# A change to a kernel

A Trainium2 kernel in raw Bass. Each change is traced through the code before it is run; then its result is given, and at the end why.

## The inputs

From the reference program:

~~~python
kernel_name = 'mk_xattn_ffn_d2_seqx_r8_77e9d5'
~~~

The reference program's inputs, by name, type and shape:

~~~text
x: float32 [4, 256, 256]
itok_BxS_13_99985: int32 [4, 256]
ctx_2048: float32 [4, 256, 256]
L0_ffn_weight: bfloat16 [256, 256]
L1_xattn_Wq: float32 [256, 256]
L1_xattn_bq: float32 [256]
L1_xattn_Wkv: float32 [256, 512]
L1_xattn_bkv: float32 [512]
L1_xattn_Wp: float32 [256, 256]
L1_xattn_bp: float32 [256]
L1_ffn_weight: float32 [256, 256]
L1_ffn_bias: float32 [256]
~~~

## The kernel

This version passes the check below. Parts that the changes do not touch are left out, as marked.

~~~python
from contextlib import ExitStack
import concourse.bass as bass
from concourse import mybir
P = 128
F32 = mybir.dt.float32
BF16 = mybir.dt.bfloat16
I16 = mybir.dt.int16
I32 = mybir.dt.int32
ALU = mybir.AluOpType
ACT = mybir.ActivationFunctionType
AX = mybir.AxisListType
EPS = 1e-5
ROUND = 1.5 * 2.0 ** 23
E4M3_MAX = 448.0
E4M3_MIN_NORMAL = 2.0 ** -6
E4M3_ROUND = 1.5 * 2.0 ** 20
LN255 = 5.541263545158426
VOCAB = 12500
PARTS = 3
def build(nc, x, tok, ctx_in, w8, wq, bq, wkv, bkv, wp, bp, wt, bt, out):
    T = x.shape[0] * x.shape[1]
    D = x.shape[2]
    NT = T // P
    NK = ctx_in.shape[0] * ctx_in.shape[1]
    KT = NK // P
    E = ctx_in.shape[0]
    C = D // P
    H = 16
    HD = D // H
    NP = H // 2
    PER = VOCAB // E
    SCALE = 1.0 / HD ** 0.5
# ... lines 33 to 37 left out
    with ExitStack() as st:
        def sb(name, shape, dt=F32):
            return st.enter_context(nc.sbuf_tensor(name, shape, dt))
        def sem(name):
            return st.enter_context(nc.semaphore(name))
        xs = sb("xs", [P, NT, D])
# ... lines 44 to 52 left out
        w8_s = sb("w8_s", [P, C, D], BF16)
        wt_s = sb("wt_s", [P, C, D])
        bkv_b = sb("bkv_b", [P, 2 * D])
        bq_b = sb("bq_b", [P, D])
        bp_b = sb("bp_b", [P, D])
        bt_b = sb("bt_b", [P, D])
        identf = sb("identf", [P, P])
        identb = sb("identb", [P, P], BF16)
        onesf = sb("onesf", [P, P])
        half = sb("half", [P, NT])
        kv = sb("kv", [P, KT, 2 * D])
        kmax = sb("kmax", [P, KT, H])
        kscale = sb("kscale", [P, KT, H])
        kinv = sb("kinv", [P, KT, H])
        kq = sb("kq", [P, KT, H, HD])
        krest = sb("krest", [P, KT, H, HD])
        ksplit = sb("ksplit", [P, KT * H, 4, HD], BF16)
        keysT = sb("keysT", [P, H, NK], BF16)
        vmax = sb("vmax", [P, D])
# ... lines 72 to 110 left out
        G = 2
        NG = NT // G
# ... lines 113 to 119 left out
        qscale = sb("qscale", [P, NT, H])
        qinv = sb("qinv", [P, NT, H])
        qint = ksplit[:, :, :, :].rearrange("p (t h) s d -> p t h (s d)", h=H)
        qT = kv[:, :, :].bitcast(BF16).rearrange("p t (j q) -> p t j q", q=P)
        nmax = sb("nmax", [P, 4])
        ebias = sb("ebias", [P, 4])
        qcur = sb("qcur", [P, H])
        prob = sb("prob", [P, 2, NK], I16)
        probT = sb("probT", [P, 2, KT, P], BF16)
        lsum = sb("lsum", [P, NT, H])
        linv = sb("linv", [P, H])
# ... lines 131 to 133 left out
        ps = st.enter_context(nc.psum_tensor("ps", [P, 8, 512], F32))
        Z = ps[:, 0:2, :].rearrange("p a (e d) -> p (a e) d", d=D)
        Y = ps[:, 2:4, :].rearrange("p a (e d) -> p (a e) d", d=D)
        TRB = [4, 5]
        KVB = [6, 7]
        NS = 3
        T_all = ps[:, 6, :].bitcast(BF16)
        PV = ps[:, 7, 0:D]
# ... lines 142 to 145 left out
        consts = sem("consts")
# ... lines 147 to 165 left out
        s_full, bias_ready, exp_done = sem("s_full"), sem("bias_ready"), sem("exp_done")
        t_full, t_used_d, t_used_a, pv_done = sem("t_full"), sem("t_used_d"), sem("t_used_a"), sem("pv_done")
        st3, rstd3, h3_ready = sem("st3"), sem("rstd3"), sem("h3_ready")
        h3T_full, h3T_ready, q_full, qraw_ready = sem("h3T_full"), sem("h3T_ready"), sem("q_full"), sem("qraw_ready")
        qinv_ready, qn_ready, qint_ready = sem("qinv_ready"), sem("qn_ready"), sem("qint_ready")
        qT_full, qT_a, qT_d, qcur_ready = sem("qT_full"), sem("qT_a"), sem("qT_d"), sem("qcur_ready")
        att_ready, attT_full, attT_ready, proj_full = sem("att_ready"), sem("attT_full"), sem("attT_ready"), sem("proj_full")
        st4, rstd4, h4_ready, h4T_full, h4T_ready = sem("st4"), sem("rstd4"), sem("h4_ready"), sem("h4T_full"), sem("h4T_ready")
        tern_full, x3b_ready, x4b_ready, x4_ready = sem("tern_full"), sem("x3b_ready"), sem("x4b_ready"), sem("x4_ready")
        max_ready, keysT2, scaled_wp = sem("max_ready"), sem("keysT2"), sem("scaled_wp")
        stored = sem("stored")
        def dve_moves(u):
            return u % 8 in (0, 2, 4, 6, 7)
        DM = sum(dve_moves(u) for u in range(H))
        AM = H - DM
        def moved(eng, t, u):
            if dve_moves(u):
                eng.wait_ge(t_used_d, t * DM + sum(dve_moves(i) for i in range(u + 1)))
            else:
                eng.wait_ge(t_used_a, t * AM + sum(not dve_moves(i) for i in range(u + 1)))
        def key_bank(j):
            return 6 if j < 4 else 4 + j % 2
        block = st.enter_context(nc.Block())
        @block.sync
        def _(sp):
            for g in range(2):
                sp.dma_start(ctx[:, 4 * g:4 * g + 4, :], ctx_v[:, 4 * g:4 * g + 4, :]).then_inc(ld_ctx[g], 16)
            sp.dma_start(wkv_s[:, :, :], wkv.rearrange("(c p) n -> p c n", p=P)).then_inc(ld_wkv, 16)
            sp.dma_start(w8_s[:, :, :], w8.rearrange("(c p) n -> p c n", p=P)).then_inc(ld_w8, 16)
            sp.dma_start(wt_s[:, :, :], wt.rearrange("(c p) n -> p c n", p=P)).then_inc(ld_wt, 16)
# ... lines 196 to 204 left out
        def _(pool):
            n = [0]
            def step(ins):
                n[0] += 1
                ins.then_inc(pool_done, 1)
                pool.wait_ge(pool_done, n[0])
            g = nc.gpsimd
            g.memset(identf[:, :], 0.0).then_inc(consts, 1)
            g.memset(identb[:, :], 0.0).then_inc(consts, 1)
            g.memset(onesf[:, :], 1.0).then_inc(consts, 1)
            g.memset(half[:, :], -0.5).then_inc(consts, 1)
            pool.wait_ge(consts, 4)
            for m in (identf, identb):
                g.affine_select(out=m[:, :], in_=m[:, :], compare_op=ALU.not_equal, fill=1.0, base=0,
                                pattern=[[-1, P]], channel_multiplier=1).then_inc(idents, 1)
            g.memset(ksplit[:, :, PARTS, :], 0.0).then_inc(consts, 1)
            g.memset(keysT[:, :, :].bitcast(F32), 0.0).then_inc(consts, 1)
            def inverse_root(mean, var, ve, rs, nm, h, signal):
                step(g.tensor_scalar(ve, var, EPS, None, ALU.add))
                step(g.tensor_tensor(rs, ve, h, ALU.pow))
                step(g.tensor_tensor(nm, mean, rs, ALU.mult))
                g.tensor_scalar(nm, nm, -1.0, None, ALU.mult).then_inc(signal, 1)
            pool.wait_ge(stats_ready, 1)
            inverse_root(mv[:, :, 0], mv[:, :, 1], vareps[:, :], rstd[:, :], nmr[:, :], half[:, :], rstd_ready)
            def keys_and_values(s):
                kk = kv[:, :, 0:D].rearrange("p r (h d) -> p r h d", d=HD)
                def wide(a):
                    return a[:, :, :].unsqueeze(3).broadcast_to([P, KT, H, HD])
                if s == 0:
                    pool.wait_ge(kinv_ready, 1)
                    g.tensor_tensor(kq[:, :, :, :], kk, wide(kinv), ALU.mult).then_inc(kn_ready, 1)
                if s == 1:
                    pool.wait_ge(kround, 1)
                    g.tensor_tensor(krest[:, :, :, :], kq[:, :, :, :], wide(kscale), ALU.mult).then_inc(kd_ready, 1)
                k3 = krest[:, :, :, :].rearrange("p r h d -> p (r h) d")
                if s == 2:
                    pool.wait_ge(khi, 1)
                    g.tensor_tensor(k3, k3, ksplit[:, :, 0, :], ALU.subtract).then_inc(krest1, 1)
                if s == 3:
                    pool.wait_ge(kmid, 1)
                    g.tensor_tensor(k3, k3, ksplit[:, :, 1, :], ALU.subtract).then_inc(krest2, 1)
                if s == 4:
                    pool.wait_ge(vinv_ready, 1)
                    g.tensor_tensor(vq[:, :, :], kv[:, :, D:2 * D],
                                    vinv[:, :].unsqueeze(1).broadcast_to([P, KT, D]), ALU.mult).then_inc(vn_ready, 1)
            for s in range(NT):
                if s < 5:
                    keys_and_values(s)
                pool.wait_ge(st2, s + 1)
                inverse_root(mv[:, s, 0:1], mv[:, s, 1:2], vareps[:, s:s + 1], rstd[:, s:s + 1],
                             nmr[:, s:s + 1], half[:, 0:1], rstd2)
            for g8 in range(NG):
                pool.wait_ge(o8_ready, g8 + 1)
                xg = xs[:, G * g8:G * g8 + G, :].rearrange("p t d -> p (t d)")
                g.tensor_tensor(xg, xg, o8[:, g8 % 2, :], ALU.add).then_inc(x2_ready, 1)
            def norms(signal_in, n_in, lo, hi, signal):
                pool.wait_ge(signal_in, n_in)
                inverse_root(mv[:, lo:hi, 0], mv[:, lo:hi, 1], vareps[:, lo:hi], rstd[:, lo:hi],
                             nmr[:, lo:hi], half[:, 0:hi - lo], signal)
            for k in range(2):
                norms(st3, k + 1, k * NT // 2, (k + 1) * NT // 2, rstd3)
            pool.wait_ge(qinv_ready, 1)
            g.tensor_tensor(qraw[:, NT // 2:, :, :], qraw[:, NT // 2:, :, :],
                            qinv[:, NT // 2:, :].unsqueeze(3).broadcast_to([P, NT // 2, H, HD]),
                            ALU.mult).then_inc(qn_ready, 1)
            def exp_bias(t, u):
                i = t * H + u
                pool.wait_ge(max_ready, i + 1)
                if i >= 4:
                    pool.wait_ge(exp_done, i - 3)
                g.tensor_scalar(ebias[:, u % 4:u % 4 + 1], nmax[:, u % 4:u % 4 + 1], qcur[:, u:u + 1],
                                LN255, ALU.mult, ALU.add).then_inc(bias_ready, 1)
            for t in range(NT):
                if t >= 1:
                    pool.wait_ge(bias_ready, t * H)
                step(g.tensor_copy(qcur[:, :], qscale[:, t, :]))
                for u in range(H):
                    exp_bias(t, u)
            pool.wait_ge(ld_b, 48)
            for t in range(NT):
                step(g.tensor_tensor(xs[:, t, :], xs[:, t, :], bp_b[:, :], ALU.add))
            pool.sem_inc(x3b_ready, 1)
            for g2 in range(NG):
                norms(st4, g2 + 1, G * g2, G * g2 + G, rstd4)
                for t in range(G * g2, G * g2 + G):
                    last = g.tensor_tensor(x4[:, t, :], xs[:, t, :], bt_b[:, :], ALU.add)
                last.then_inc(x4b_ready, 1)
        @block.scalar
        def _(act):
            a = nc.scalar
            act.dma_start(xs[:, :, :], x_v).then_inc(ld_x, 16)
            act.dma_start(tokens[:, :], tok_v).then_inc(ld_tok, 16)
            act.dma_start(bkv_b[:, :], bkv.partition_broadcast(P)).then_inc(ld_bkv, 16)
            for g in range(2):
                act.wait_ge(ctxT_full, 2 * g + 2)
                a.copy(ctxT[:, 1, 512 * g:512 * g + 512], ps[:, 2 * g + 1, :]).then_inc(ctxT_a, 1)
            act.wait_ge(rstd_ready, 1)
            for t in range(NT):
                a.activation(hs[:, t, :], xs[:, t, :], ACT.Identity, bias=nmr[:, t:t + 1],
                             scale=rstd[:, t:t + 1]).then_inc(h_ready, 1)
            def copy_hT(t):
                act.wait_ge(hT_full, t + 1)
                if t >= 2:
                    act.wait_ge(z_full, t - 1)
                a.copy(hT[:, t % 2, 0:C, :], ps[:, TRB[0], 0:D].rearrange("p (c q) -> p c q", c=C)).then_inc(hT_ready, 1)
            def copy_guT(t):
                act.wait_ge(guT_full, t + 1)
                if t >= 2:
                    act.wait_ge(y_full, t - 1)
                a.copy(guT[:, t % 2, :, :], ps[:, TRB[1], 0:D].rearrange("p (c q) -> p c q", c=C)).then_inc(guT_ready, 1)
            def second_norm(t):
                act.wait_ge(rstd2, t + 1)
                a.activation(hs[:, t, :], xs[:, t, :], ACT.Identity, bias=nmr[:, t:t + 1],
                             scale=rstd[:, t:t + 1]).then_inc(h2_ready, 1)
            def key_parts(s):
                k3 = krest[:, :, :, :].rearrange("p r h d -> p (r h) d")
                for i, (need, done) in enumerate(((kd_ready, khi), (krest1, kmid), (krest2, klo))):
                    if s == 3 + i:
                        act.wait_ge(need, 1)
                        a.copy(ksplit[:, :, i, :], k3).then_inc(done, 1)
            def copy_keys(j):
                if j == 0:
                    act.wait_ge(consts, 6)
                act.wait_ge(keysT_full, j + 1)
                a.copy(keysT[0:64, 2 * j, :], ps[0:64, key_bank(j), :].bitcast(BF16)).then_inc(keysT_ready, 1)
            copy_hT(0)
            for s in range(NT + 1):
                if s >= 1:
                    copy_guT(s - 1)
                if s + 1 < NT:
                    copy_hT(s + 1)
                if s < NT:
                    act.wait_ge(z_sel, s + 1)
                    if s >= 2:
                        act.wait_ge(gu_ready, s - 1)
                    a.activation(sig[:, s % 2, :], zsel[:, s % 2, :], ACT.Sigmoid).then_inc(sig_ready, 1)
                if s == NT:
# ... lines 342 to 350 left out
            for j in range(4, NP):
                copy_keys(j)
            act.wait_ge(hinv_ready, 1)
            def scale_ft(g):
                if g >= 2:
                    act.wait_ge(h8_ready, g - 1)
                a.activation(ft[:, g % 2, :], hs[:, G * g:G * g + G, :].rearrange("p t d -> p (t d)"), ACT.Copy,
                             scale=hinv[:, 0:1]).then_inc(ft_ready, 1)
            scale_ft(0)
            for g in range(NG):
                if g + 1 < NG:
                    scale_ft(g + 1)
                act.wait_ge(h8T_full, g + 1)
                a.copy(h8T[:, g % 2, :, :].rearrange("p c q -> p (c q)"),
                       ps[:, 6 + g % 2, :].bitcast(BF16)[:, 0:G * D]).then_inc(h8T_ready, 1)
                act.wait_ge(o8_full, g + 1)
                if g >= 2:
                    act.wait_ge(x2_ready, g - 1)
                a.activation(o8[:, g % 2, :], ps[:, g % 2, :], ACT.Copy, scale=sab[:, 0:1]).then_inc(o8_ready, 1)
            def third_norm(t):
                act.wait_ge(rstd3, 1 + t // (NT // 2))
                a.activation(hs[:, t, :], xs[:, t, :], ACT.Identity, bias=nmr[:, t:t + 1],
                             scale=rstd[:, t:t + 1]).then_inc(h3_ready, 1)
            def copy_group(g, full, dst, bank, free_after, signal):
                act.wait_ge(full, g + 1)
                if g >= 2:
                    act.wait_ge(free_after, g - 1)
                a.copy(dst[:, g % 2, :, :].rearrange("p c q -> p (c q)"), ps[:, bank, :]).then_inc(signal, 1)
            for t in range(G):
                third_norm(t)
            for g in range(NG):
                if g + 1 < NG:
                    for t in range(G * (g + 1), G * (g + 2)):
                        third_norm(t)
                copy_group(g, h3T_full, hT, g, q_full, h3T_ready)
            for t in range(0, NT, 2):
                act.wait_ge(qT_full, t + 1)
                a.copy(qT[:, t, :, :].rearrange("p j q -> p (j q)"), ps[:, t, :].bitcast(BF16)).then_inc(qT_a, 1)
            def head_exp(t, u):
                act.wait_ge(bias_ready, t * H + u + 1)
                i = t * H + u
                if i >= 2:
                    act.wait_ge(t_full, i - 1)
                a.activation(prob[:, u % 2, :], ps[:, 2 * (i % NS):2 * (i % NS) + 2, :].rearrange("p a n -> p (a n)"),
                             ACT.Exp, bias=ebias[:, u % 4:u % 4 + 1], scale=qscale[:, t, u:u + 1],
                             accum_out=lsum[:, t, u:u + 1]).then_inc(exp_done, 1)
            def head_move(t, u):
                if not dve_moves(u):
                    i = t * H + u
                    act.wait_ge(t_full, i + 1)
                    if i >= 2:
                        act.wait_ge(pv_done, i - 1)
                    a.copy(probT[:, u % 2, :, :].rearrange("p k q -> p (k q)"),
                           T_all.bitcast(I16)).then_inc(t_used_a, 1)
            for t in range(NT):
                for u in range(H):
                    head_exp(t, u)
                    if u >= 1:
                        head_move(t, u - 1)
                    elif t >= 1:
                        head_move(t - 1, H - 1)
            head_move(NT - 1, H - 1)
            def fourth_norm(t):
                act.wait_ge(rstd4, 1 + t // G)
                a.activation(hs[:, t, :], xs[:, t, :], ACT.Identity, bias=nmr[:, t:t + 1],
                             scale=rstd[:, t:t + 1]).then_inc(h4_ready, 1)
            for g in range(NG):
                copy_group(g, attT_full, attT, g, proj_full, attT_ready)
                if g >= 1:
                    for t in range(G * (g - 1), G * g):
# ... lines 421 to 428 left out
        def _(dve):
            v = nc.vector
            n = [0]
            def step(ins):
                n[0] += 1
                ins.then_inc(dve_done, 1)
                dve.wait_ge(dve_done, n[0])
# ... lines 436 to 465 left out
            def wide_wait():
                wide_uses[0] += 1
                dve.wait_ge(wide_full, wide_uses[0])
            def wide_free(ins):
                ins.then_inc(wide_used, 1)
                dve.wait_ge(wide_used, wide_uses[0])
            def fp8_round(t, e, q, signal):
                step(v.tensor_scalar(e.bitcast(I32), t.bitcast(I32), 0x7F800000, None, ALU.bitwise_and))
                step(v.tensor_scalar(e, e, E4M3_MIN_NORMAL, E4M3_ROUND, ALU.max, ALU.mult))
                step(v.tensor_tensor(t, t, e, ALU.add))
                v.tensor_tensor(q, t, e, ALU.subtract).then_inc(signal, 1)
            def background(s):
# ... lines 478 to 498 left out
                if s == 3:
                    wide_wait()
                    wide_free(v.tensor_reduce(w1[:, 0:1], ps[0:1, 7, 0:P], AX.X, ALU.max))
                    v.tensor_scalar(w1[:, 1:2], w1[:, 0:1], 1.0 / E4M3_MAX, 1e-12, ALU.mult, ALU.max).then_inc(w_ready, 1)
                if s == 4:
                    wide_wait()
# ... lines 505 to 508 left out
                if s == 5:
# ... lines 510 to 512 left out
                    dve.wait_ge(vn_ready, 1)
                    v.tensor_scalar(vals[:, :, :], vq[:, :, :], ROUND, ROUND, ALU.add, ALU.subtract).then_inc(vals_ready, 1)
                if s == 6:
                    dve.wait_ge(ld_wt, 16)
# ... lines 517 to 534 left out
            def largest_h(t):
                dve.wait_ge(h2_ready, t + 1)
                v.tensor_reduce(hmax[:, t:t + 1], hs[:, t, :], AX.X, ALU.max,
                                apply_absolute_value=True).then_inc(hmax_ready, 1)
            def add_experts(t):
                dve.wait_ge(y_full, t + 1)
                for e in range(E):
                    step(v.scalar_tensor_tensor(xs[:, t, :], Y[:, e, :], mask[:, e, t:t + 1], xs[:, t, :],
                                                ALU.mult, ALU.add))
                step(v.bn_stats(stats[:, t, :], xs[:, t, :]))
                v.bn_aggr(mv[:, t, :], stats[:, t, :]).then_inc(st2, 1)
            def copy_keys(j):
                if j == 0:
                    dve.wait_ge(consts, 6)
                dve.wait_ge(keysT_full, j + 1)
                v.tensor_copy(keysT[64:128, 2 * j + 1, :], ps[64:128, key_bank(j), :].bitcast(BF16)).then_inc(keysT2, 1)
            for s in range(NT + 1):
                if s < NT:
                    zs = zsel[:, s % 2, :]
                    dve.wait_ge(z_full, s + 1)
                    step(v.tensor_scalar(zs, Z[:, 0, :], mask[:, 0, s:s + 1], None, ALU.mult))
                    for e in range(1, E):
                        ins = v.scalar_tensor_tensor(zs, Z[:, e, :], mask[:, e, s:s + 1], zs, ALU.mult, ALU.add)
# ... lines 558 to 560 left out
                    dve.wait_ge(z_sel, s + 1)
                    v.tensor_tensor(zz[:, s % 2, :], zs, zs, ALU.mult).then_inc(dve_done, 1)
                    n[0] += 1
                    dve.wait_ge(sig_ready, s + 1)
                    dve.wait_ge(dve_done, n[0])
                    if s >= 2:
                        dve.wait_ge(guT_full, s - 1)
                    v.tensor_tensor(gu[:, s % 2, :], zz[:, s % 2, :], sig[:, s % 2, :], ALU.mult).then_inc(gu_ready, 1)
                if s >= NT - 1:
                    copy_keys(2 * (s - NT + 1))
# ... lines 571 to 582 left out
            dve.wait_ge(hmax_ready, NT)
            v.tensor_reduce(hmax1[:, :], hmax[:, :], AX.X, ALU.max).then_inc(hmax_ready, 1)
            wide_wait()
            wide_free(v.tensor_reduce(h1[:, 0:1], ps[0:1, 7, 0:P], AX.X, ALU.max))
            v.tensor_scalar(h1[:, 1:2], h1[:, 0:1], 1.0 / E4M3_MAX, 1e-12, ALU.mult, ALU.max).then_inc(hmax_ready, 1)
            wide_wait()
            wide_free(v.tensor_copy(hscale[:, :], ps[:, 7, 0:1]))
            v.tensor_tensor(sab[:, :], hscale[:, :], w8scale[:, :], ALU.mult)
            v.reciprocal(hinv[:, :], hscale[:, :]).then_inc(hinv_ready, 1)
            for g0 in range(0, NG, 2):
                pair = (g0, g0 + 1)
# ... lines 594 to 612 left out
            def q_stats(g):
                dve.wait_ge(x2_ready, g + 1)
                for t in range(G * g, G * g + G):
                    v.bn_stats(stats[:, t, :], xs[:, t, :]).then_inc(dve_done, 1)
                n[0] += G
                dve.wait_ge(dve_done, n[0])
                for t in range(G * g, G * g + G):
                    last = v.bn_aggr(mv[:, t, :], stats[:, t, :])
                return last
# ... lines 622 to 627 left out
            for g in range(NG):
                dve.wait_ge(q_full, g + 1)
                v.tensor_tensor(qraw[:, G * g:G * g + G, :, :].rearrange("p t h d -> p t (h d)"),
                                ps[:, 4 + g, :].rearrange("p (t d) -> p t d", d=D), bq_g,
                                ALU.add).then_inc(qraw_ready, 1)
            dve.wait_ge(qraw_ready, NG)
            step(v.tensor_reduce(qmax[:, :, :], qraw[:, :, :, :], AX.X, ALU.max, apply_absolute_value=True))
            step(v.tensor_scalar(qscale[:, :, :], qmax[:, :, :], SCALE / 127.0, 1e-8, ALU.mult, ALU.max))
            step(v.reciprocal(qinv[:, :, :], qscale[:, :, :]))
            v.tensor_scalar(qinv[:, :, :], qinv[:, :, :], SCALE, None, ALU.mult).then_inc(qinv_ready, 1)
            dve.wait_ge(qinv_ready, 1)
            h2 = NT // 2
# ... lines 640 to 645 left out
                for i in range(PARTS):
                    last = v.tensor_scalar(ksplit[:, half_no * h2 * H:(half_no + 1) * h2 * H, i, :],
                                           qraw[:, part, :, :].rearrange("p t h d -> p (t h) d"), ROUND, ROUND,
                                           ALU.add, ALU.subtract)
                last.then_inc(qint_ready, 1)
            for t in range(1, NT, 2):
                dve.wait_ge(qT_full, t + 1)
                v.tensor_copy(qT[:, t, :, :].rearrange("p j q -> p (j q)"), ps[:, t, :].bitcast(BF16)).then_inc(qT_d, 1)
            def head_max(t, u):
                i = t * H + u
                dve.wait_ge(s_full, i + 1)
                if i >= 4:
                    dve.wait_ge(bias_ready, i - 3)
                v.tensor_reduce(nmax[:, u % 4:u % 4 + 1],
                                     ps[:, 2 * (i % NS):2 * (i % NS) + 2, :].rearrange("p a n -> p (a n)"),
                                     AX.X, ALU.max, negate=True).then_inc(max_ready, 1)
            def head_move(t, u):
                if dve_moves(u):
                    i = t * H + u
                    dve.wait_ge(t_full, i + 1)
                    if i >= 2:
                        dve.wait_ge(pv_done, i - 1)
                    v.tensor_copy(probT[:, u % 2, :, :].rearrange("p k q -> p (k q)"),
                                  T_all.bitcast(I16)).then_inc(t_used_d, 1)
            def divide(t):
                dve.wait_ge(exp_done, (t + 1) * H)
                step(v.reciprocal(linv[:, :], lsum[:, t, :]))
                dve.wait_ge(pv_done, (t + 1) * H)
                v.tensor_tensor(att[:, t, :].rearrange("p (h d) -> p h d", d=HD),
                                PV.rearrange("p (h d) -> p h d", d=HD),
                                linv[:, :].unsqueeze(2).broadcast_to([P, H, HD]), ALU.mult).then_inc(att_ready, 1)
            for t in range(NT):
                for u in range(H):
                    head_max(t, u)
                    if u >= 2:
                        head_move(t, u - 2)
                    elif t >= 1:
                        head_move(t - 1, H - 2 + u)
                    if u == 2 and t >= 1:
                        divide(t - 1)
            head_move(NT - 1, H - 2)
            head_move(NT - 1, H - 1)
            divide(NT - 1)
            dve.wait_ge(x3b_ready, 1)
            for g in range(NG):
                dve.wait_ge(proj_full, g + 1)
                xg = xs[:, G * g:G * g + G, :].rearrange("p t d -> p (t d)")
                step(v.tensor_tensor(xg, ps[:, 4 + g, :], xg, ALU.add))
                for t in range(G * g, G * g + G):
                    v.bn_stats(stats[:, t, :], xs[:, t, :]).then_inc(dve_done, 1)
                n[0] += G
                dve.wait_ge(dve_done, n[0])
                for t in range(G * g, G * g + G):
                    last = v.bn_aggr(mv[:, t, :], stats[:, t, :])
                last.then_inc(st4, 1)
            for g in range(NG):
                dve.wait_ge(tern_full, g + 1)
                dve.wait_ge(x4b_ready, g + 1)
                xg = x4[:, G * g:G * g + G, :].rearrange("p t d -> p (t d)")
                v.tensor_tensor(xg, ps[:, 4 + g, :], xg, ALU.add).then_inc(x4_ready, 1)
        @block.tensor
        def _(pe):
# ... lines 708 to 726 left out
            def expert_hT(t):
                pe.wait_ge(h_ready, t + 1)
                if t >= 1:
                    pe.wait_ge(hT_ready, t)
                for c in range(C):
                    last = m.transpose(ps[:, TRB[0], c * P:(c + 1) * P], hs[:, t, c * P:(c + 1) * P], identf[:, :])
                last.then_inc(hT_full, 1)
            def expert_product(bank, lhs, full):
                for b in range(2):
                    for c in range(C):
                        last = m.matmul(ps[:, bank + b, :], lhs[:, c, :], ctxT[:, c, 512 * b:512 * b + 512],
                                        start=(c == 0), stop=(c == C - 1))
                last.then_inc(full, 1)
            def background(s):
# ... lines 741 to 756 left out
                if s == 3:
                    pe.wait_ge(w_ready, 2)
                    pe.wait_ge(wide_used, 3)
                    m.matmul(ps[:, 7, 0:1], onesf[0:1, :], w1[:, 1:2], start=True, stop=True).then_inc(wide_full, 1)
                if s == 4:
                    pe.wait_ge(w_ready, 3)
# ... lines 763 to 770 left out
                    pe.wait_ge(wide_used, 5)
                    for c in range(C):
                        for i in range(C):
                            last = m.transpose(ps[:, 7, i * D + c * P:i * D + (c + 1) * P],
                                               wtern[:, c, i * P:(i + 1) * P], identf[:, :])
                    last.then_inc(wide_full, 1)
            def keys_pair(j):
                if j == 0:
                    pe.wait_ge(klo, 1)
                    pe.wait_ge(consts, 6)
                elif j == 4:
                    pe.wait_ge(hT_ready, NT)
                    pe.wait_ge(guT_ready, NT)
                elif j < 4 or j >= 6:
                    done = j if j < 4 else j - 1
                    pe.wait_ge(keysT_ready, done)
                    pe.wait_ge(keysT2, done)
                for r in range(KT):
                    last = m.transpose(ps[:, key_bank(j), :].bitcast(BF16)[:, r * P:(r + 1) * P], k4[:, r, j, :], identb[:, :])
                last.then_inc(keysT_full, 1)
            k4 = ksplit[:, :, :, :].rearrange("p (r j a) s d -> p r j (a s d)", r=KT, a=2)
            def expert_gu(t):
                pe.wait_ge(gu_ready, t + 1)
                if t >= 1:
                    pe.wait_ge(guT_ready, t)
                for c in range(C):
                    last = m.transpose(ps[:, TRB[1], c * P:(c + 1) * P], gu[:, t % 2, c * P:(c + 1) * P], identf[:, :])
                last.then_inc(guT_full, 1)
# ... lines 799 to 824 left out
            pe.wait_ge(hmax_ready, NT + 2)
            m.matmul(ps[:, 7, 0:1], onesf[0:1, :], h1[:, 1:2], start=True, stop=True).then_inc(wide_full, 1)
            pe.wait_ge(wide_used, 8)
            for g in range(NG):
# ... lines 829 to 847 left out
            def turn_group(g, src, bank, need, full):
                pe.wait_ge(need, G * g + G)
                for t in range(G * g, G * g + G):
                    for c in range(C):
                        k = (t % G) * C + c
                        last = m.transpose(ps[:, bank, k * P:(k + 1) * P], src[:, t, c * P:(c + 1) * P], identf[:, :])
                last.then_inc(full, 1)
            def product_group(g, lhs, w, bank, need, full):
                pe.wait_ge(need, g + 1)
                for i in range(G):
                    for c in range(C):
                        last = m.matmul(ps[:, bank, i * D:(i + 1) * D], lhs[:, g % 2, i * C + c, :], w[:, c, :],
                                        start=(c == 0), stop=(c == C - 1))
                last.then_inc(full, 1)
# ... lines 862 to 865 left out
                    product_group(g - 1, hT, wq_s, 4 + g - 1, h3T_ready, q_full)
            pe.wait_ge(qraw_ready, NG)
            for t in range(NT):
                pe.wait_ge(qint_ready, 1 + t // (NT // 2))
                for j in range(NP):
                    last = m.transpose(ps[:, t, :].bitcast(BF16)[:, j * P:(j + 1) * P],
                                       qint[:, t, 2 * j:2 * j + 2, :].rearrange("p a x -> p (a x)"), identb[:, :])
                last.then_inc(qT_full, 1)
            def scores(t, u):
                i = t * H + u
                if i >= NS:
                    pe.wait_ge(exp_done, i - NS + 1)
                for b in range(2):
                    last = m.matmul(ps[:, 2 * (i % NS) + b, :], qT[:, t, u // 2, :], keysT[:, u, 512 * b:512 * b + 512],
                                    start=True, stop=True)
                last.then_inc(s_full, 1)
            def turn(t, u):
                i = t * H + u
                pe.wait_ge(exp_done, i + 1)
                if i >= 1:
                    moved(pe, *divmod(i - 1, H))
                for k in range(KT):
                    last = m.transpose(T_all[:, k * P:(k + 1) * P], prob[:, u % 2, k * P:(k + 1) * P].bitcast(BF16), identb[:, :])
                last.then_inc(t_full, 1)
            def weigh(t, u):
                moved(pe, t, u)
                if u == 0 and t >= 1:
                    pe.wait_ge(att_ready, t)
                for k in range(KT):
                    last = m.matmul(PV[:, u * HD:(u + 1) * HD], probT[:, u % 2, k, :], vals[:, k, u * HD:(u + 1) * HD],
                                    start=(k == 0), stop=(k == KT - 1))
                last.then_inc(pv_done, 1)
            pe.wait_ge(vals_ready, 1)
            pe.wait_ge(qT_a, NT // 2)
            pe.wait_ge(qT_d, NT // 2)
            for u in range(NS):
                scores(0, u)
            for t in range(NT):
                for u in range(H):
                    turn(t, u)
                    if u + NS < H:
                        scores(t, u + NS)
                    elif t + 1 < NT:
                        scores(t + 1, u + NS - H)
                    if u >= 1:
                        weigh(t, u - 1)
                    elif t >= 1:
                        weigh(t - 1, H - 1)
            weigh(NT - 1, H - 1)
            pe.wait_ge(scaled_wp, 1)
            for g in range(NG + 1):
                if g < NG:
                    turn_group(g, att, g, att_ready, attT_full)
                if g >= 1:
                    product_group(g - 1, attT, wp_s, 4 + g - 1, attT_ready, proj_full)
            for g in range(NG + 1):
                if g < NG:
# ... lines 923 to 928 left out
_NAMES = ["x", "itok_BxS_13_99985", "ctx_2048", "L0_ffn_weight", "L1_xattn_Wq", "L1_xattn_bq", "L1_xattn_Wkv",
          "L1_xattn_bkv", "L1_xattn_Wp", "L1_xattn_bp", "L1_ffn_weight", "L1_ffn_bias"]
def kernel(**inputs):
# ... lines 932 to 936 left out
    for name in _NAMES:
        a = np.ascontiguousarray(inputs[name])
        arrays[f"in_{name}"] = a
        args.append(nc.dram_tensor(f"in_{name}", a.shape, mybir.dt.from_np(a.dtype), kind="ExternalInput").ap())
    shape = inputs["x"].shape
    out = nc.dram_tensor("out_0", shape, mybir.dt.float32, kind="ExternalOutput").ap()
# ... lines 943 to 946 left out
~~~

## The check

Each version is built for the chip and then run in the instruction-level simulator with its race detector on. The run must end, and the outputs must be finite and agree with the reference within bounds. A version can fail by a data race, a semaphore race, a deadlock, NaN or inf, wrong values, a read of memory that it has not written, or a refusal by the build. The simulator fills memory that was never written with NaN and refuses most reads of bytes that still belong to an earlier tile.

## Change 1, to the kernel above

~~~diff
--- before.py
+++ after.py
@@ -59,6 +59,7 @@
         identf = sb("identf", [P, P])
         identb = sb("identb", [P, P], BF16)
         onesf = sb("onesf", [P, P])
+        ln255 = sb("ln255", [P, 1])
         half = sb("half", [P, NT])
         kv = sb("kv", [P, KT, 2 * D])
         kmax = sb("kmax", [P, KT, H])
@@ -172,6 +173,7 @@
         att_ready, attT_full, attT_ready, proj_full = sem("att_ready"), sem("attT_full"), sem("attT_ready"), sem("proj_full")
         st4, rstd4, h4_ready, h4T_full, h4T_ready = sem("st4"), sem("rstd4"), sem("h4_ready"), sem("h4T_full"), sem("h4T_ready")
         tern_full, x3b_ready, x4b_ready, x4_ready = sem("tern_full"), sem("x3b_ready"), sem("x4b_ready"), sem("x4_ready")
+        linv_ready, scaled_max = sem("linv_ready"), sem("scaled_max")
         max_ready, keysT2, scaled_wp = sem("max_ready"), sem("keysT2"), sem("scaled_wp")
         stored = sem("stored")
         def dve_moves(u):
@@ -183,6 +185,29 @@
                 eng.wait_ge(t_used_d, t * DM + sum(dve_moves(i) for i in range(u + 1)))
             else:
                 eng.wait_ge(t_used_a, t * AM + sum(not dve_moves(i) for i in range(u + 1)))
+        S_BUF = [u % NS for u in range(H - 1)] + [1]
+        def last_user(u):
+            d = 1
+            while S_BUF[(u - d) % H] != S_BUF[u]:
+                d += 1
+            return d
+        SCORES_AT = {}
+        for u in range(H):
+            at = u - min(last_user(u), NS)
+            SCORES_AT.setdefault(at % H, []).append((u, at < 0))
+        def before(t, u, d=1):
+            return (t, u - d) if u >= d else (t - 1, u - d + H)
+        def count(t, u):
+            return t * H + (u + 1)
+        def first_tile(t):
+            return isinstance(t, int) and t == 0
+        def score_bank(u):
+            return ps[:, 2 * S_BUF[u]:2 * S_BUF[u] + 2, :].rearrange("p a n -> p (a n)")
+        def tiles(engine, body):
+            body(0)
+            with engine.Fori(1, NT - 1) as t:
+                body(t)
+            body(NT - 1)
         def key_bank(j):
             return 6 if j < 4 else 4 + j % 2
         block = st.enter_context(nc.Block())
@@ -213,7 +238,8 @@
             g.memset(identb[:, :], 0.0).then_inc(consts, 1)
             g.memset(onesf[:, :], 1.0).then_inc(consts, 1)
             g.memset(half[:, :], -0.5).then_inc(consts, 1)
-            pool.wait_ge(consts, 4)
+            g.memset(ln255[:, :], LN255).then_inc(consts, 1)
+            pool.wait_ge(consts, 5)
             for m in (identf, identb):
                 g.affine_select(out=m[:, :], in_=m[:, :], compare_op=ALU.not_equal, fill=1.0, base=0,
                                 pattern=[[-1, P]], channel_multiplier=1).then_inc(idents, 1)
@@ -268,22 +294,25 @@
                             qinv[:, NT // 2:, :].unsqueeze(3).broadcast_to([P, NT // 2, H, HD]),
                             ALU.mult).then_inc(qn_ready, 1)
             def exp_bias(t, u):
-                i = t * H + u
-                pool.wait_ge(max_ready, i + 1)
-                if i >= 4:
-                    pool.wait_ge(exp_done, i - 3)
-                g.tensor_scalar(ebias[:, u % 4:u % 4 + 1], nmax[:, u % 4:u % 4 + 1], qcur[:, u:u + 1],
-                                LN255, ALU.mult, ALU.add).then_inc(bias_ready, 1)
-            for t in range(NT):
-                if t >= 1:
+                pool.wait_ge(max_ready, count(t, u))
+                if not (first_tile(t) and u < 4):
+                    pool.wait_ge(exp_done, count(*before(t, u, 4)))
+                slot = slice(u % 4, u % 4 + 1)
+                g.tensor_tensor(ebias[:, slot], nmax[:, slot], qcur[:, u:u + 1], ALU.mult).then_inc(scaled_max, 1)
+                pool.wait_ge(scaled_max, count(t, u))
+                g.tensor_tensor(ebias[:, slot], ebias[:, slot], ln255[:, 0:1], ALU.add).then_inc(bias_ready, 1)
+            def attention(t):
+                if not first_tile(t):
                     pool.wait_ge(bias_ready, t * H)
-                step(g.tensor_copy(qcur[:, :], qscale[:, t, :]))
+                g.tensor_copy(qcur[:, :], qscale[:, t, :]).then_inc(qcur_ready, 1)
+                pool.wait_ge(qcur_ready, t + 1)
                 for u in range(H):
                     exp_bias(t, u)
+                    if u == H // 2:
+                        g.tensor_tensor(xs[:, t, :], xs[:, t, :], bp_b[:, :], ALU.add).then_inc(x3b_ready, 1)
             pool.wait_ge(ld_b, 48)
-            for t in range(NT):
-                step(g.tensor_tensor(xs[:, t, :], xs[:, t, :], bp_b[:, :], ALU.add))
-            pool.sem_inc(x3b_ready, 1)
+            pool.wait_ge(h3_ready, NT)
+            tiles(pool, attention)
             for g2 in range(NG):
                 norms(st4, g2 + 1, G * g2, G * g2 + G, rstd4)
                 for t in range(G * g2, G * g2 + G):
@@ -324,7 +353,7 @@
                         a.copy(ksplit[:, :, i, :], k3).then_inc(done, 1)
             def copy_keys(j):
                 if j == 0:
-                    act.wait_ge(consts, 6)
+                    act.wait_ge(consts, 7)
                 act.wait_ge(keysT_full, j + 1)
                 a.copy(keysT[0:64, 2 * j, :], ps[0:64, key_bank(j), :].bitcast(BF16)).then_inc(keysT_ready, 1)
             copy_hT(0)
@@ -387,28 +416,24 @@
                 act.wait_ge(qT_full, t + 1)
                 a.copy(qT[:, t, :, :].rearrange("p j q -> p (j q)"), ps[:, t, :].bitcast(BF16)).then_inc(qT_a, 1)
             def head_exp(t, u):
-                act.wait_ge(bias_ready, t * H + u + 1)
-                i = t * H + u
-                if i >= 2:
-                    act.wait_ge(t_full, i - 1)
-                a.activation(prob[:, u % 2, :], ps[:, 2 * (i % NS):2 * (i % NS) + 2, :].rearrange("p a n -> p (a n)"),
-                             ACT.Exp, bias=ebias[:, u % 4:u % 4 + 1], scale=qscale[:, t, u:u + 1],
-                             accum_out=lsum[:, t, u:u + 1]).then_inc(exp_done, 1)
+                act.wait_ge(bias_ready, count(t, u))
+                if not (first_tile(t) and u < 2):
+                    act.wait_ge(t_full, count(*before(t, u, 2)))
+                a.activation(prob[:, u % 2, :], score_bank(u), ACT.Exp, bias=ebias[:, u % 4:u % 4 + 1],
+                             scale=qscale[:, t, u:u + 1], accum_out=lsum[:, t, u:u + 1]).then_inc(exp_done, 1)
             def head_move(t, u):
                 if not dve_moves(u):
-                    i = t * H + u
-                    act.wait_ge(t_full, i + 1)
-                    if i >= 2:
-                        act.wait_ge(pv_done, i - 1)
+                    act.wait_ge(t_full, count(t, u))
+                    if not (first_tile(t) and u < 2):
+                        act.wait_ge(pv_done, count(*before(t, u, 2)))
                     a.copy(probT[:, u % 2, :, :].rearrange("p k q -> p (k q)"),
                            T_all.bitcast(I16)).then_inc(t_used_a, 1)
-            for t in range(NT):
+            def attention(t):
                 for u in range(H):
                     head_exp(t, u)
-                    if u >= 1:
-                        head_move(t, u - 1)
-                    elif t >= 1:
-                        head_move(t - 1, H - 1)
+                    if not (first_tile(t) and u < 1):
+                        head_move(*before(t, u))
+            tiles(act, attention)
             head_move(NT - 1, H - 1)
             def fourth_norm(t):
                 act.wait_ge(rstd4, 1 + t // G)
@@ -545,7 +570,7 @@
                 v.bn_aggr(mv[:, t, :], stats[:, t, :]).then_inc(st2, 1)
             def copy_keys(j):
                 if j == 0:
-                    dve.wait_ge(consts, 6)
+                    dve.wait_ge(consts, 7)
                 dve.wait_ge(keysT_full, j + 1)
                 v.tensor_copy(keysT[64:128, 2 * j + 1, :], ps[64:128, key_bank(j), :].bitcast(BF16)).then_inc(keysT2, 1)
             for s in range(NT + 1):
@@ -652,41 +677,38 @@
                 dve.wait_ge(qT_full, t + 1)
                 v.tensor_copy(qT[:, t, :, :].rearrange("p j q -> p (j q)"), ps[:, t, :].bitcast(BF16)).then_inc(qT_d, 1)
             def head_max(t, u):
-                i = t * H + u
-                dve.wait_ge(s_full, i + 1)
-                if i >= 4:
-                    dve.wait_ge(bias_ready, i - 3)
-                v.tensor_reduce(nmax[:, u % 4:u % 4 + 1],
-                                     ps[:, 2 * (i % NS):2 * (i % NS) + 2, :].rearrange("p a n -> p (a n)"),
-                                     AX.X, ALU.max, negate=True).then_inc(max_ready, 1)
+                dve.wait_ge(s_full, count(t, u))
+                if not (first_tile(t) and u < 4):
+                    dve.wait_ge(bias_ready, count(*before(t, u, 4)))
+                v.tensor_reduce(nmax[:, u % 4:u % 4 + 1], score_bank(u), AX.X, ALU.max,
+                                negate=True).then_inc(max_ready, 1)
             def head_move(t, u):
                 if dve_moves(u):
-                    i = t * H + u
-                    dve.wait_ge(t_full, i + 1)
-                    if i >= 2:
-                        dve.wait_ge(pv_done, i - 1)
+                    dve.wait_ge(t_full, count(t, u))
+                    if not (first_tile(t) and u < 2):
+                        dve.wait_ge(pv_done, count(*before(t, u, 2)))
                     v.tensor_copy(probT[:, u % 2, :, :].rearrange("p k q -> p (k q)"),
                                   T_all.bitcast(I16)).then_inc(t_used_d, 1)
             def divide(t):
-                dve.wait_ge(exp_done, (t + 1) * H)
-                step(v.reciprocal(linv[:, :], lsum[:, t, :]))
-                dve.wait_ge(pv_done, (t + 1) * H)
+                dve.wait_ge(exp_done, count(t, H - 1))
+                v.reciprocal(linv[:, :], lsum[:, t, :]).then_inc(linv_ready, 1)
+                dve.wait_ge(linv_ready, t + 1)
+                dve.wait_ge(pv_done, count(t, H - 1))
                 v.tensor_tensor(att[:, t, :].rearrange("p (h d) -> p h d", d=HD),
                                 PV.rearrange("p (h d) -> p h d", d=HD),
                                 linv[:, :].unsqueeze(2).broadcast_to([P, H, HD]), ALU.mult).then_inc(att_ready, 1)
-            for t in range(NT):
+            def attention(t):
                 for u in range(H):
                     head_max(t, u)
-                    if u >= 2:
-                        head_move(t, u - 2)
-                    elif t >= 1:
-                        head_move(t - 1, H - 2 + u)
-                    if u == 2 and t >= 1:
+                    if not (first_tile(t) and u < 2):
+                        head_move(*before(t, u, 2))
+                    if u == 2 and not first_tile(t):
                         divide(t - 1)
+            tiles(dve, attention)
             head_move(NT - 1, H - 2)
             head_move(NT - 1, H - 1)
             divide(NT - 1)
-            dve.wait_ge(x3b_ready, 1)
+            dve.wait_ge(x3b_ready, NT)
             for g in range(NG):
                 dve.wait_ge(proj_full, g + 1)
                 xg = xs[:, G * g:G * g + G, :].rearrange("p t d -> p (t d)")
@@ -777,7 +799,7 @@
             def keys_pair(j):
                 if j == 0:
                     pe.wait_ge(klo, 1)
-                    pe.wait_ge(consts, 6)
+                    pe.wait_ge(consts, 7)
                 elif j == 4:
                     pe.wait_ge(hT_ready, NT)
                     pe.wait_ge(guT_ready, NT)
@@ -872,45 +894,45 @@
                                        qint[:, t, 2 * j:2 * j + 2, :].rearrange("p a x -> p (a x)"), identb[:, :])
                 last.then_inc(qT_full, 1)
             def scores(t, u):
-                i = t * H + u
-                if i >= NS:
-                    pe.wait_ge(exp_done, i - NS + 1)
+                d = last_user(u)
+                if not (first_tile(t) and u < d):
+                    pe.wait_ge(exp_done, count(*before(t, u, d)))
                 for b in range(2):
-                    last = m.matmul(ps[:, 2 * (i % NS) + b, :], qT[:, t, u // 2, :], keysT[:, u, 512 * b:512 * b + 512],
+                    last = m.matmul(ps[:, 2 * S_BUF[u] + b, :], qT[:, t, u // 2, :], keysT[:, u, 512 * b:512 * b + 512],
                                     start=True, stop=True)
                 last.then_inc(s_full, 1)
             def turn(t, u):
-                i = t * H + u
-                pe.wait_ge(exp_done, i + 1)
-                if i >= 1:
-                    moved(pe, *divmod(i - 1, H))
+                pe.wait_ge(exp_done, count(t, u))
+                if not (first_tile(t) and u < 1):
+                    moved(pe, *before(t, u))
                 for k in range(KT):
                     last = m.transpose(T_all[:, k * P:(k + 1) * P], prob[:, u % 2, k * P:(k + 1) * P].bitcast(BF16), identb[:, :])
                 last.then_inc(t_full, 1)
             def weigh(t, u):
                 moved(pe, t, u)
-                if u == 0 and t >= 1:
+                if u == 0 and not first_tile(t):
                     pe.wait_ge(att_ready, t)
                 for k in range(KT):
                     last = m.matmul(PV[:, u * HD:(u + 1) * HD], probT[:, u % 2, k, :], vals[:, k, u * HD:(u + 1) * HD],
                                     start=(k == 0), stop=(k == KT - 1))
                 last.then_inc(pv_done, 1)
+            def attention(t):
+                final = isinstance(t, int) and t == NT - 1
+                for u in range(H):
+                    turn(t, u)
+                    for w, next_tile in SCORES_AT.get(u, []):
+                        if not next_tile:
+                            scores(t, w)
+                        elif not final:
+                            scores(t + 1, w)
+                    if not (first_tile(t) and u < 1):
+                        weigh(*before(t, u))
             pe.wait_ge(vals_ready, 1)
             pe.wait_ge(qT_a, NT // 2)
             pe.wait_ge(qT_d, NT // 2)
             for u in range(NS):
                 scores(0, u)
-            for t in range(NT):
-                for u in range(H):
-                    turn(t, u)
-                    if u + NS < H:
-                        scores(t, u + NS)
-                    elif t + 1 < NT:
-                        scores(t + 1, u + NS - H)
-                    if u >= 1:
-                        weigh(t, u - 1)
-                    elif t >= 1:
-                        weigh(t - 1, H - 1)
+            tiles(pe, attention)
             weigh(NT - 1, H - 1)
             pe.wait_ge(scaled_wp, 1)
             for g in range(NG + 1):
~~~

### Trace

1. The diff, in order.
- New SBUF `ln255` [P,1].
- New semaphores `linv_ready`, `scaled_max`; the declared `qcur_ready` comes into use.
- New helpers: `S_BUF`, `last_user`, `SCORES_AT`, `before`, `count`, `first_tile`, `score_bank`, `tiles` (first tile, a `Fori` over 1..NT-2, last tile).
- Pool: one more memset, `consts` gate 4→5; `exp_bias` split in two; `qcur` signalled; `xs` bias add moved into the tile loop; `x3b_ready` now once per tile.
- Other engines: `consts` gates 6→7.
- Scalar: `head_exp`, `head_move` re-indexed.
- Vector: `head_max`, `head_move`, `divide` re-indexed; `x3b_ready` wait becomes NT.
- Tensor: `scores`, `turn`, `weigh` re-indexed; score placement comes from `SCORES_AT`.

2. `ln255` and `consts`. Pool increments: identf, identb, onesf, half, ln255 make 5 before the gate, then the ksplit and keysT memsets make 7. The waits at 7 therefore cover both later memsets, and `ln255` is written before its Pool read. Left-out lines may also wait on `consts`; nothing is claimed of them.

3. `exp_bias`. Can the add read a stale product? The multiply increments `scaled_max` and `pool.wait_ge(scaled_max, count(t, u))` precedes the add; every increment is Pool's, one per head, so count 16t+u+1 is exactly this multiply. Does the multiply overwrite a bias still in use? It waits for `exp_done` of four heads back, which used the same slot. `nmax` is rewritten only after `bias_ready` of four heads back. Operands are SBUF on Pool, legal since no PSUM is touched.

4. `qcur`. The copy for tile t waits `bias_ready >= 16t`, hence all earlier reads are complete, and the multiply waits `qcur_ready >= t+1`. `qscale` was ready at Pool's earlier `qinv_ready` wait.

5. `xs` add. Third-norm reads of `xs` on Scalar finish before `pool.wait_ge(h3_ready, NT)` passes. Vector's statistics reads precede `st3`, which precedes `rstd3` and h3. The later Vector add waits `x3b_ready >= NT`, all of it Pool increments. This closes.

6. `S_BUF` by hand, NS=3, H=16: heads 0..14 use 0,1,2,0,1,2,...,2 (head 14 uses 2), head 15 uses 1. `last_user`: head 0 looks back over 15(1), 14(2), 13(1), 12(0): d=4. Head 1: 0(0), 15(1): d=2. Head 2: 1, 0, 15, 14(2): d=4. Heads 3..14: d=3. Head 15: 14(2), 13(1): d=2.

Does `scores` then wait for the right exponent? Head (1,0) waits for exp of (0,12), which used banks 0-1. Head (0,15) waits for (0,13), banks 2-3. Head (1,1) waits for (0,15), banks 2-3. Head (1,2) waits for (0,14), banks 4-5. Each exponent itself followed its max, so both readers of the bank are done. Overwrite protection holds.

7. `SCORES_AT`, with at = u - min(d,3), filled in ascending u:
- u=0: at=-3, key 13, `(0, True)`.
- u=1: at=-1, key 15, `(1, True)`.
- u=2: at=-1, key 15, `(2, True)`.
- u=3..14: keys 0..11, False.
- u=15: at=13, key 13, appended as `(15, False)`.

Key 13 is thus `[(0, True), (15, False)]`. Tensor's loop walks the list in that order, so after `turn(t, 13)` it issues `scores(t + 1, 0)` and only then `scores(t, 15)`.

8. Does the issue order matter to `s_full`? `head_max` waits `dve.wait_ge(s_full, count(t, u))`, which assumes that increments come in head order. Run tile 0: the prologue gives 3; turns 0..11 issue heads 3..14, giving 15. Turn 13 issues (1,0): `s_full` becomes 16 when banks 0-1 are written. Then (0,15) writes banks 2-3 and makes 17.

Vector's `head_max(0, 15)` waits for count(0,15)=16. That is met by the increment of (1,0). It then reads `score_bank(15)`, banks 2-3, while `scores(0, 15)` is still to be written or in progress.

9. Could another wait order that read after the write? `head_max(0, 15)` also waits `bias_ready >= count(0, 11)` = 12, which says nothing of scores (0,15). The preceding Vector work is `head_max(0,14)` and `head_move(0,12)`; the latter waits `t_full >= 13` and `pv_done >= 11`, both earlier than turn 13's scores. Nothing waits for 17 here. The read of banks 2-3 is unordered with Tensor's matmuls of `scores(0, 15)`. The Trainium skill's PSUM page says simultaneous accesses by two engines to one bank and quadrant are a collision, not arbitrated, so no hardware order rescues it.

10. Which trips? Tile 0 and every middle trip issue the pair in the wrong order. The last tile skips the `next_tile` entry, so its order is right. Increments all come from Tensor, whose matmuls complete in program order by the Trainium skill's TensorE page, so the semaphore's value is well defined; it is just the wrong producer's.

11. Deadlock? Turn 14 needs exp of head 14, whose scores came at turn 11; turn 15 needs exp of head 15, whose max may pass at 16; (1,1) and (1,2) are issued at turn 15; `head_max(1,0)` waits 17, reached at turn 13. `weigh(1,0)` at turn 1 waits `att_ready >= 1`; `divide(0)` needs `pv_done >= 16` from `weigh(0,15)` at turn (1,0). No cycle.

12. Remaining indices. DM=10, AM=6; `moved` with t-1 gives t*10-10 plus a constant, consistent with one increment per move. `before(t,0,2)` is (t-1,14), matching old arithmetic. `linv`: the reciprocal is followed by `linv_ready >= t+1`. Register-indexed tiles and waits in `Fori` are builder matters that the printed lines do not decide.

13. Weighing. The certain fault on printed lines is the swapped pair at turn 13: the max of head 15 is let through by the next tile's head 0, first in tile 0. The forecast is a data race on PSUM banks 2-3 between Tensor's writes and Vector's read. Wrong values would be the later consequence; a build refusal of the dynamic indexing is the smaller alternative.

Verdict before the run: it fails with a data race (chance of passing: 4 in 100).

### Result

The version failed with a data race.

~~~text
PsumBankConflict: PSUM bank conflict (core 0): DVE READ(ps) and the earlier PE WRITE(ps) both use PSUM bank 2, partitions 0-31, and nothing orders them: the earlier instruction is PE instruction #577 and engine DVE is only synchronized with PE instructions through #576.
Prior Instruction I-2681 :  PE Matmult wait:S[exp_done]>=14 out=[dt.float32@ps_set+1024:[[4096, 128], [1, 512]]] in=[dt.bfloat16@keysT_set+15360:[[16384, 128], [1, 512]], dt.bfloat16@kv_set+896:[[8192, 128], [1, 128]]] start_tensor_calc=True stop_tensor_calc=True tile_size=(128, 128) tile_position=(0, 0) 
Current Instruction I-1626 : DVE TensorReduce wait:S[bias_ready]>=12 out=[dt.float32@nmax_set+3:[[4, 128], [1, 1]]] in=[dt.float32@ps_set+1024:[[4096, 128], [1, 1024]]] op=AluOpType.max axis=AxisListType.X negate=True  update:S[max_ready]++1
~~~

## Trying a fix

Steps 7 and 8 found it: PE #577 on bank 2, with `exp_done>=14` and keysT offset 15360 = 15*1024, is `scores(0, 15)`; DVE's `bias_ready>=12` marks `head_max(0, 15)`, cleared through #576 only. The repair must issue current-tile scores before next-tile ones.

~~~diff
--- before.py
+++ after.py
@@ -921,5 +921,5 @@
                 for u in range(H):
                     turn(t, u)
-                    for w, next_tile in SCORES_AT.get(u, []):
+                    for w, next_tile in sorted(SCORES_AT.get(u, []), key=lambda entry: entry[1]):
                         if not next_tile:
                             scores(t, w)
~~~

False sorts before True, so turn 13 issues head 15 and then the next tile's head 0: `s_full` reaches 16 and 17 in head order. Key 15 keeps heads 1 and 2 in order because the sort is stable. Counts, banks and waits stay as they were, and head 15 needs only the exponent of head 13. A fault inside the `Fori` trips that the early stop hid is the remaining risk. Chance of passing: 86 in 100.

The patched version passed the check.

The run confirms that the order at turn 13 was the fault and that no other fault stops the check, `Fori` trips included; the patched version was not run on a chip. The patch cures the fault: it changes the order of one pair of score groups in all tiles but the last, and adds no wait. It gives up no part of the change. Sorting the lists once, where `SCORES_AT` is built, would serve as well.

## Why change 1 failed

The rule that decides the case is in the code: where each of a producer's groups increments the same count, a wait for that count covers a group only if that group's increment must be among those that make up the count. Before the change, Tensor issued `scores(t, u + NS)` and wrapped to the next tile in step, so the n-th increment of `s_full` was the n-th head's.

The fault would be real on a chip too: the Trainium skill's PSUM page says that a Tensor write and a Vector read on one bank and quadrant at once raise an error and return wrong data, and old scores may be read (not run).

The trace in hindsight. The forecast before the first run was right, and steps 7, 8 and 10 decide the case and hold. Step 12 left the `Fori` indexing undecided: the failing run settles that this version was built and simulated as far as the conflict, and the patched version passed the whole check. That agrees with step 11's finding of no deadlock, though that step traced the unsorted order. Step 2 noted unseen `consts` waits without resting on them.

To carry over. When a change derives issue order from a table while consumers wait on a running count, list the producer's groups in order around the wrap to the next tile and check that the group each wait needs is among the increments which that wait counts.
